# A change to a kernel

A Trainium2 kernel in raw Bass. Each change is traced through the code before it is run; then its result is given, and at the end why.

## The inputs

From the reference program:

~~~python
kernel_name = 'mk_decoder_postln_d1_seqx_r4_e0d5b6'
~~~

The reference program's inputs, by name, type and shape:

~~~text
x: float32 [2, 1024, 256]
ctx_1024: float32 [2, 77, 256]
mask_BxSxS2_ik1: int32 [2, 1024, 77]
L0_attn_Wq: float32 [256, 256]
L0_attn_Wk: float32 [256, 256]
L0_attn_Wv: float32 [256, 256]
L0_xattn_Wq: float32 [256, 256]
L0_xattn_bq: float32 [256]
L0_xattn_Wk: float32 [256, 256]
L0_xattn_bk: float32 [256]
L0_xattn_Wv: float32 [256, 256]
L0_xattn_bv: float32 [256]
L0_xattn_Wo: float32 [256, 256]
L0_xattn_bo: float32 [256]
L0_ffn_Wg: float32 [256, 8]
L0_ffn_bg: float32 [8]
L0_ffn_W1: float32 [8, 256, 512]
L0_ffn_b1: float32 [8, 512]
L0_ffn_W2: float32 [8, 512, 256]
L0_ffn_b2: float32 [8, 256]
L0_ffn_gamma: float32 [256]
L0_ffn_beta: float32 [256]
~~~

## The kernel

This version passes the check below. Parts that the changes do not touch are left out, as marked.

~~~python
from contextlib import ExitStack
import concourse.bass as bass
from concourse import mybir
ALU = mybir.AluOpType
ACT = mybir.ActivationFunctionType
AX_X = mybir.AxisListType.X
F32 = mybir.dt.float32
BF16 = mybir.dt.bfloat16
I32 = mybir.dt.int32
U32 = mybir.dt.uint32
P = 128
B, S, D = 2, 1024, 256
# ... lines 13 to 15 left out
NT = B * S // P
# ... lines 17 to 55 left out
HT = NT // 2
# ... lines 57 to 62 left out
def build(nc, t):
    with ExitStack() as ctx:
# ... lines 65 to 81 left out
        before = sb("before", [P, P])
# ... lines 83 to 104 left out
        spot = sb("spot", [P, HT, NE])
        spots = sb("spots", [P, 2, HT, NE])
# ... lines 107 to 109 left out
        fill = sb("fill", [P, NE, 8])
# ... lines 111 to 177 left out
        yg = sb("yg", [P, HT, 2, D])
# ... lines 179 to 196 left out
        chain, root_wanted, root_done = map(sem, ("chain", "root_wanted", "root_done"))
# ... lines 198 to 215 left out
        chosen_done, ranks_ready, row_done, tab_done = map(sem, ("chosen_done", "ranks_ready", "row_done", "tab_done"))
# ... lines 217 to 221 left out
        yg_loaded = [sem(f"yg_loaded{i}") for i in range(HT)]
# ... lines 223 to 232 left out
        RANKS = [bank[3][:, c:c + (HT + 1) * NE].rearrange("p (n e) -> p n e", e=NE) for c in (FREE, 128)]
# ... lines 234 to 243 left out
        def _(sp):
# ... lines 245 to 322 left out
            def load_block(m):
                h, i = m // HB, m % HB
                if i == 0:
                    sp.wait_ge(scattered[h], 16 * 2 * HT)
# ... lines 327 to 358 left out
        def _(pe):
# ... lines 360 to 452 left out
            def turn_x1(g):
# ... lines 454 to 457 left out
                elif g == 1:
                    pe.wait_ge(o_normed, UNITS + 1)
                elif g > 1:
# ... lines 461 to 471 left out
            def scores2(n, half):
# ... lines 473 to 475 left out
                if half == 0:
# ... lines 477 to 480 left out
                    elif n == 11:
                        pe.wait_ge(logits_taken, 1)
                    elif n == NT - 1:
# ... lines 484 to 539 left out
            def logits2(g):
# ... lines 541 to 543 left out
                elif g:
# ... lines 545 to 550 left out
            def rank(g):
# ... lines 552 to 557 left out
                for i in range(4):
                    n = 4 * (g % 2) + i
                    pe.matmul(RANKS[h][:, n, :], before16[:, :], chosen[:, 4 * g + i, :], start=(n == 0), stop=True, skip_group_check=True)
                    later = chosen[:, 4 * g + i:4 * g + i + 1, :].to_broadcast([P, HT - n, NE])
                    mm = pe.matmul(RANKS[h][:, n + 1:HT + 1, :], ones16[:, :], later, start=(n == 0), stop=True, skip_group_check=True)
# ... lines 563 to 574 left out
            def unit(it, k, last):
                u = it * 4 + k
                def ahead(i):
                    if i < STEPS:
                        scores(u, k, i)
                    elif not (last and k == 3):
# ... lines 581 to 597 left out
                for m in range(KT):
# ... lines 599 to 612 left out
                    if last and k == 3:
                        if m == 0:
                            turn_x1(0)
                        elif m == 1:
# ... lines 617 to 619 left out
                        elif m in START2:
# ... lines 621 to 700 left out
            for m in range(BLOCKS):
# ... lines 702 to 708 left out
                elif m == 3:
                    logits2(TG - 1)
                elif m == 5:
# ... lines 712 to 714 left out
        def _(dve):
# ... lines 716 to 788 left out
            def add_attention(tiles):
                marks = {}
                for n in list(tiles) + [None]:
# ... lines 792 to 841 left out
            def top_two(g):
                tiles = slice(4 * g, 4 * g + 4)
                dve.wait_ge(logits_ready, g + 1)
                dve.tensor_tensor(logits[:, tiles, :], LOGITS[g].rearrange("p (n e) -> p n e", e=NE),
# ... lines 846 to 853 left out
                link(dve.tensor_copy(topf[:, tiles, :], topi[:, tiles, :]))
                for j in range(2):
                    pk = dve.tensor_tensor(pick[:, j, tiles, :], iota[:, 0:NE].rearrange("p (o e) -> p o e", o=1).to_broadcast([P, 4, NE]),
                                           topf[:, tiles, j:j + 1].to_broadcast([P, 4, NE]), ALU.is_equal)
                link(pk)
                dve.tensor_tensor(chosen[:, tiles, :], pick[:, 0, tiles, :], pick[:, 1, tiles, :], ALU.add).then_inc(chosen_done, 1)
            def place(h):
                tiles = slice(HT * h, HT * h + HT)
                count, ends, starts = (blocks[:, i, :] for i in range(3))
                total = RANKS[h][:, HT, :]
                dve.wait_ge(ranks_ready, 2 * h + 2)
                link(dve.tensor_tensor(fill[:, :, :], total.rearrange("p (e o) -> p e o", o=1).to_broadcast([P, NE, 8]),
                                       efull[:, :].rearrange("p (o j) -> p o j", o=1).to_broadcast([P, NE, 8]), ALU.is_gt))
                link(dve.tensor_reduce(count, fill[:, :, :], AX_X, ALU.add))
                link(dve.tensor_tensor(fill[:, :, :], upto[:, :, :], count.rearrange("p (o e) -> p o e", o=1).to_broadcast([P, NE, NE]), ALU.mult))
                link(dve.tensor_reduce(ends, fill[:, :, :], AX_X, ALU.add))
                link(dve.tensor_tensor(starts, ends, count, ALU.subtract))
                link(dve.scalar_tensor_tensor(spot[:, :, :], starts.rearrange("p (o e) -> p o e", o=1).to_broadcast([P, HT, NE]), float(P),
                                              RANKS[h][:, 0:HT, :], ALU.mult, ALU.add))
                for j in range(2):
                    ml = dve.tensor_tensor(spots[:, j, :, :], pick[:, j, tiles, :], spot[:, :, :], ALU.mult)
                link(ml)
                link(dve.tensor_reduce(rowf[:, :, tiles], spots[:, :, :, :], AX_X, ALU.add))
                dve.tensor_copy(rowof[:, :, tiles], rowf[:, :, tiles]).then_inc(row_done, 1)
                link(dve.tensor_tensor(past[:, :, :], ends[:, 0:NE - 1].rearrange("p (o e) -> p o e", o=1).to_broadcast([P, HB, NE - 1]),
                                       iota[:, 0:HB].rearrange("p (i o) -> p i o", o=1).to_broadcast([P, HB, NE - 1]), ALU.is_le))
                link(dve.tensor_reduce(table[:, :], past[:, :, :], AX_X, ALU.add))
                dve.tensor_copy(tab[:, h, :], table[:, :]).then_inc(tab_done, 1)
                dve.tensor_tensor(gw[:, tiles, 0], top[:, tiles, 1], top[:, tiles, 0], ALU.subtract).then_inc(gap_done, 1)
            def weigh(h):
                tiles = slice(HT * h, HT * h + HT)
                dve.wait_ge(gap_exp, h + 1)
                link(dve.tensor_scalar(gw[:, tiles, 3], gw[:, tiles, 1], 1.0, None, ALU.add))
                link(dve.reciprocal(gw[:, tiles, 2], gw[:, tiles, 3]))
                link(dve.tensor_tensor(gw[:, tiles, 3], gw[:, tiles, 1], gw[:, tiles, 2], ALU.mult))
# ... lines 889 to 897 left out
                dve.wait_ge(hh_done, m + 1)
                dve.tensor_tensor(hl[:, m % 2, :, :], hid[:, m % 2, :, :], hh[:, m % 2, :, :], ALU.subtract).then_inc(hl_done, 1)
            def keep_y(m):
                h, i = m // HB, m % HB
                e = dve.value_load(tab[0:1, h, i:i + 1], min_val=0, max_val=NE - 1)
                dve.wait_ge(y_ready, m + 1)
                if m == 0:
                    dve.wait_ge(b2_loaded, 16)
                if m >= YB:
                    dve.wait_ge(ys_stored[m % YB], 16 * (m // YB))
                dve.tensor_tensor(ysb[:, m % YB, :], bank[Y_BANK[m % 2]][:, 0:D],
                                  b2[:, bass.ds(e, 1), :].rearrange("p o d -> p (o d)"), ALU.add).then_inc(y_done, 1)
            def mix(g):
                h = g // 2
                for n in range(4 * g, 4 * g + 4):
                    dve.wait_ge(yg_loaded[n % HT], 32 * h + 32)
                    ins = dve.scalar_tensor_tensor(acc[:, n, :], yg[:, n % HT, 0, :], gw[:, n, 2:3], xres[:, n, :], ALU.mult, ALU.add)
                link(ins)
                for n in range(4 * g, 4 * g + 4):
                    ins = dve.scalar_tensor_tensor(acc[:, n, :], yg[:, n % HT, 1, :], gw[:, n, 3:4], acc[:, n, :], ALU.mult, ALU.add)
                ins.then_inc(mixed, 1)
                dve.wait_ge(mixed, g + 1)
                group_stats(g)
            def normalise(u):
                sums = bank[7].rearrange("p (q j c) -> p q j c", q=4, c=VW)
                dve.wait_ge(o_turned, u + 2)
                dve.reciprocal(rden[:, :].rearrange("p (q j) -> p q j", q=4), sums[:, :, :, HD]).then_inc(o_recip, 1)
                dve.wait_ge(o_recip, u + 1)
                inv = rden[:, :].rearrange("p (q j o) -> p q j o", q=4, o=1).to_broadcast([P, 4, GH, HD])
                dst = attn[:, u // 4, u % 4, :, :].rearrange("p q (j d) -> p q j d", d=HD)
                dve.tensor_tensor(dst, sums[:, :, :, 0:HD], inv, ALU.mult).then_inc(o_normed, 1)
            def unit(it, k, last):
                u = it * 4 + k
                if last and k == 3:
                    normalise(u - 1)
                else:
                    for p in range(AHEAD, 16):
                        reduce_max(u + 1, k + 1, p)
                        if p == AHEAD + 2 and u:
                            normalise(u - 1)
                    negate(u + 1, k + 1)
                if last and k == 2:
                    keep_negrows(u + 1, k + 1)
                elif not (last and k == 3):
                    for p in range(AHEAD):
                        reduce_max(u + 2, k + 2, p)
                        if p == 0:
                            keep_negrows(u + 1, k + 1)
                if last and k == 3:
                    dve.wait_ge(mask_step, MASK_STEPS)
                    take(0)
                    take(1)
                    sum_probs(0)
                    take(2)
                    norm_x1(1)
                    sum_probs(1)
                if last and k == 2:
                    dve.wait_ge(loaded["late_loaded"], 16 * LATE)
                    dve.wait_ge(v_done, V_JOBS)
                    dve.wait_ge(o_normed, 2 * KT // 2 + 1)
                    link(add_attention(range(KT)))
                    moments(0, KT)
                    norm_x1(0)
            for it in range(3):
                for k in range(4):
                    unit(it, k, False)
            for k in range(4):
                unit(3, k, True)
            normalise(UNITS - 1)
            for n in range(NT):
                g, i = n // 4, n % 4
                for m in DIVIDED[i]:
                    if 1 < n + m < NT:
                        sum_probs(n + m)
                if n == 4:
                    root_moments(KT, NT)
                    norm_x1(2)
                if i == 0 and g:
                    bn = residual2(g - 1)
                if n + FAR < NT:
# ... lines 978 to 985 stand in the diff
                        link(bn)
                        start_moments(KT, NT)
                if i == 3 and g == 1:
                    norm_x1(3)
                if n - 1 in NORM2:
                    j = NORM2.index(n - 1)
                    root_moments(4 * j, 4 * j + 4)
                    norm_x2(j)
                if n in NORM2:
# ... lines 995 to 1000 stand in the diff
            bn = residual2(TG - 1)
            link(bn)
            start_moments(NT - 4, NT)
            def group_stats(g):
                for n in range(4 * g, 4 * g + 4):
                    dve.bn_stats(stats[:, n, :], acc[:, n, :]).then_inc(stat_done, 1)
            def await_moments(k, g):
                if g < TG - 1:
                    dve.wait_ge(mom_done, MOMENTS.index((k, g)) + 1)
                else:
                    dve.wait_ge(stat_done, 4 * ORDER.index((k, g)) + 4)
                    moments(4 * g, 4 * g + 4)
            def first_norm(g):
                await_moments(0, g)
                dve.wait_ge(xb_done, g + 1)
                tiles = range(4 * g, 4 * g + 4)
                for n in tiles:
                    ins = dve.scalar_tensor_tensor(acc[:, n, :], acc[:, n, :], lnv[:, MEAN, n:n + 1], rows["gamma"][:, :], ALU.subtract, ALU.mult)
                link(ins)
                for n in tiles:
                    ins = dve.scalar_tensor_tensor(acc[:, n, :], acc[:, n, :], lnv[:, RSTD, n:n + 1], xres[:, n, :], ALU.mult, ALU.add)
                link(ins)
                group_stats(g)
            def last_norm(g):
                await_moments(1, g)
                for n in range(4 * g, 4 * g + 4):
                    dve.tensor_scalar(acc[:, n, :], acc[:, n, :], lnv[:, MEAN, n:n + 1], lnv[:, RSTD, n:n + 1],
                                      ALU.subtract, ALU.mult).then_inc(last_done, 1)
            for m in range(BLOCKS):
                split_hidden(m)
                if m:
                    keep_y(m - 1)
                if m == 0:
                    root_moments(NT - 4, NT)
                    norm_x2(TG - 1)
                    weigh(0)
                elif m == 3:
                    low_x2(TG - 1)
                elif m == 4:
                    top_two(TG - 1)
                elif m == 6:
                    place(1)
                elif m == 8:
                    weigh(1)
                for g in range(2):
                    if m == MIX[g]:
                        mix(g)
                    if m == FIRST[g]:
                        first_norm(g)
            keep_y(BLOCKS - 1)
            for g in (2, 3):
                mix(g)
            for g in (2, 3):
                first_norm(g)
            last_norm(TG - 1)
        @block.scalar
        def _(act):
            def high(n):
                act.wait_ge(qk_ready, n + 1)
                if n >= 3:
                    act.wait_ge(parts_stored[n % 3], 48 * (n // 3))
                act.activation(parts[:, n % 3, 0, :], bank[QK_BANK[n]], ACT.Copy).then_inc(hi_done, 1)
            def keep_values(m):
                act.wait_ge(v_ready, m + 1)
                g, pair = m // 2, m % 2
                for i in range(2):
                    tile = 4 * g + 2 * pair + i
                    b, kt = tile // KT, tile % KT
                    cp = act.activation(v_all[:, b * NG:(b + 1) * NG, kt, :, 0:HD],
                                        bank[V_BANK[m]][:, i * D:(i + 1) * D].rearrange("p (g j d) -> p g j d", g=NG, d=HD), ACT.Copy)
                cp.then_inc(v_done, 1)
            soon = [(w_in[n][:, :, :], t[n].rearrange("(c p) n -> p c n", p=P)) for n in ("cwk", "cwv")]
            soon += [(ctxT[:, :, :], t["ctxT"].rearrange("(c p) n -> p c n", p=P)),
                     (block8[:, :], t["block8"]), (iota[:, :], t["iota"]),
                     (cbq[:, :], t["cbq"].rearrange("(h p) -> p h", p=P)), (cbk[:, :], t["cbk"].rearrange("(h p) -> p h", p=P)),
                     (wg[:, :, :], t["wg"].rearrange("(c p) n -> p c n", p=P)),
                     (bg[:, :], t["bg"].rearrange("(o n) -> o n", o=1).to_broadcast([P, NE]))]
            soon += [(rows[n][:, :], t[n].rearrange("(o n) -> o n", o=1).to_broadcast([P, D])) for n in ("cbv", "cbo", "gamma", "beta")]
            assert len(soon) == SOON
            with nc.allow_non_contiguous_dma(reason="small bias vectors go over the partitions"):
# ... lines 1081 to 1149 left out
            def unit(it, k, last):
                u = it * 4 + k
                for i in range(2, STEPS):
                    exps(u, k, i)
                    if last and k == 3:
                        if i == 5:
                            keep_x1T(0)
                        elif i == 9:
                            keep_q2(0)
                        elif i == 4 * START2[1] + 5:
                            exp2(0)
                        elif i == 4 * START2[2] + 5:
# ... lines 1162 to 1202 left out
            def exp_gap(h):
                act.wait_ge(gap_done, h + 1)
                act.activation(gw[:, HT * h:HT * h + HT, 1], gw[:, HT * h:HT * h + HT, 0], ACT.Exp).then_inc(gap_exp, 1)
# ... lines 1206 to 1214 left out
            for m in range(BLOCKS):
# ... lines 1216 to 1220 left out
                elif m == 7:
# ... lines 1222 to 1226 left out
        @block.gpsimd
        def _(pool):
            pool.memset(v_all[:, :, :, :, HD:HD + 1], 1.0).then_inc(v_zeroed, 1)
            pool.wait_ge(v_zeroed, 1)
            pool.memset(v_all[:, :, :, :, HD + 1:VW], 0.0).then_inc(v_zeroed, 1)
            pool.wait_ge(v_zeroed, 2)
            for i in range(2):
                pool.memset(kstack[i][MAXROW:P, :, :], 1.0).then_inc(ones_set, 1)
                pool.wait_ge(ones_set, i + 1)
            pool.memset(zeros[:, :], 0.0).then_inc(zeros_set, 1)
            pool.memset(credit[:, 0:1], 0.0).then_inc(max_taken, 2)
            pool.wait_ge(max_taken, 2)
            pool.memset(credit[:, 1:2], 0.0).then_inc(probs_ready, 2)
            pool.wait_ge(probs_ready, 2)
            pool.memset(credit[:, 2:3], 0.0).then_inc(probs_used, PR)
            pool.wait_ge(probs_used, PR)
            pool.wait_ge(loaded["const_loaded"], 16)
            pool.tensor_copy(ident16[:, :], ident[:, :]).then_inc(ones_set, 1)
            for i, (s_, k_) in enumerate(((o_copied, 1), (o_turned, 1), (o_normed, 1))):
                pool.wait_ge(ones_set, 3 + i)
                pool.memset(credit[:, 3:4], 0.0).then_inc(s_, k_)
                pool.wait_ge(s_, k_)
                pool.memset(credit[:, 4:5], 0.0).then_inc(ones_set, 1)
            count = [0]
            def step(ins):
                ins.then_inc(mask_step, 1)
                count[0] += 1
                pool.wait_ge(mask_step, count[0])
            step(pool.memset(one[:, :], 1.0))
            step(pool.memset(power[:, :], -0.5))
            step(pool.memset(vbd[:, :, :, :, :], 0.0))
            pool.memset(ones16[:, :], 1.0).then_inc(constants_done, 1)
            pool.memset(credit[:, 5:6], 0.0).then_inc(v2_zeroed, 1)
            pool.wait_ge(loaded["late_loaded"], 16 * LATE)
            pool.tensor_copy(before16[:, :], before[:, :]).then_inc(constants_done, 1)
            step(pool.tensor_scalar(cap[:, :, :], maski[:, :, :], 0.0, -NO_CAP, ALU.is_equal, ALU.mult))
            step(pool.tensor_scalar(cap[:, :, :], cap[:, :, :], NO_CAP, MASKED, ALU.add, ALU.add))
            pool.wait_ge(k2_done, 1)
            for b in range(B):
                for half in range(2):
                    step(pool.tensor_tensor(kbd[:, b, half, :, :],
                                            k2T[:, half, b * SC:(b + 1) * SC].rearrange("p (o s) -> p o s", o=1).to_broadcast([P, 8, SC]),
                                            block8[:, :].rearrange("p (h o) -> p h o", o=1).to_broadcast([P, 8, SC]), ALU.mult))
            assert count[0] == MASK_STEPS
            def fill_sorted(h, i):
                lo, hi = i * HB // FILLS, (i + 1) * HB // FILLS
                pool.dma_start(xs[h].rearrange("(p r) c -> p r c", p=P)[:, lo:hi, :],
                               zeros[:, :].bitcast(BF16)[:, 0:2 * D].rearrange("p (o c) -> p o c", o=1).to_broadcast([P, hi - lo, 2 * D])).then_inc(filled[h], 16)
            WEIGHTS = ((w1raw, w1two, t["w1"].rearrange("e (c p) f -> e p c f", p=P), w1d),
                       (w2raw, w2two, t["w2"].rearrange("e (c p) f -> e p c f", p=P), w2d))
            def fetch_weights(e, k):
                raw, two, src, dst = WEIGHTS[k]
                pool.dma_start(raw[:, :].rearrange("p (c f) -> p c f", c=src.shape[2]), src[e]).then_inc(w_fetched[k], 16)
            def split_weights(e, k):
                raw, two, src, dst = WEIGHTS[k]
                m = 2 * e + k
                pool.wait_ge(w_fetched[k], 16 * e + 16)
                if e:
                    pool.wait_ge(w_stored[k], 16 * e)
                pool.tensor_copy(two[:, 0, :], raw[:, :]).then_inc(w_split, 1)
                pool.wait_ge(w_split, 2 * m + 1)
                pool.tensor_tensor(two[:, 1, :], raw[:, :], two[:, 0, :], ALU.subtract).then_inc(w_split, 1)
                pool.wait_ge(w_split, 2 * m + 2)
                pool.dma_start(dst[:, e, :], two[:, :, :].rearrange("p h n -> p (h n)")).then_inc(w_stored[k], 16)
            pool.wait_ge(v_done, V_JOBS)
            pool.wait_ge(qk_ready, QK_JOBS)
            pool.wait_ge(zeros_set, 1)
            for k in range(2):
                fetch_weights(0, k)
            for e in range(NE):
                fill_sorted(e // FILLS, e % FILLS)
                for k in range(2):
                    split_weights(e, k)
                    if e + 1 < NE:
                        fetch_weights(e + 1, k)
            for h in range(2):
                pool.wait_ge(filled[h], 16 * FILLS)
            def root(k, lo, hi):
                pool.wait_ge(root_wanted, k)
                pool.tensor_tensor(lnv[:, 5, lo:hi], lnv[:, 1, lo:hi], power[:, lo:hi], ALU.pow).then_inc(root_done, 1)
# ... lines 1307 to 1316 stand in the diff
            def over_heads(v):
                return v.rearrange("p (h o) -> p h o", o=1).to_broadcast([P, H, SC])
            def shift(n):
                pool.wait_ge(s2_max, n + 1)
                sc = sc2[:, n % SR, :, :]
                pool.tensor_tensor(sc, sc, over_heads(max2[:, n % SR, :]), ALU.subtract).then_inc(s2_shifted, 1)
            def divide(n):
                pool.wait_ge(s2_recip, n + 1)
                sc = sc2[:, n % SR, :, :]
                pool.tensor_tensor(sc, sc, over_heads(inv2[:, n % SR, :]), ALU.mult).then_inc(p2_done, 1)
            root(1, 0, KT)
            for n in range(4):
                add_bias2(n)
            shift(0)
            shift(1)
            divide(0)
            shift(2)
            divide(1)
            for n in range(NT):
                g, i = n // 4, n % 4
                for m in DIVIDED[i]:
                    if 1 < n + m < NT:
                        divide(n + m)
                if n + FAR < NT:
                    shift(n + FAR)
                if n == 3:
                    root(2, KT, NT)
                if n in NORM2:
                    j = NORM2.index(n)
# ... lines 1346 to 1353 stand in the diff
                for i in range(HT):
                    n = HT * h + i
                    if h and i % 4 == 0:
                        pool.wait_ge(mixed, i // 4 + 1)
                    for j in range(2):
                        pool.indirect_dma_start(yg[:, i, j, :], None, ys[h], bass.IndirectOffsetOnAxis(ap=rowof[:, j, n:n + 1], axis=0)).then_inc(yg_loaded[i], 16)
            def add_beta(g):
                pool.wait_ge(mixed, g + 1)
# ... lines 1362 to 1369 stand in the diff
                ins.then_inc(pool_chain, 1)
                links[0] += 1
                pool.wait_ge(pool_chain, links[0])
            def moments(k, g):
                lo, hi = 4 * g, 4 * g + 4
                mean, var, rstd, a, b, root_ = (lnv[:, i, lo:hi] for i in range(6))
                me, ve, mo, vo = (stats[:, lo:hi, i] for i in (1, 2, 4, 5))
                pool.wait_ge(stat_done, 4 * ORDER.index((k, g)) + 4)
                link(pool.tensor_tensor(mean, me, mo, ALU.add))
                link(pool.tensor_tensor(a, me, mo, ALU.subtract))
                link(pool.tensor_tensor(b, ve, vo, ALU.add))
                link(pool.tensor_scalar(mean, mean, 0.5, None, ALU.mult))
                link(pool.tensor_tensor(a, a, a, ALU.mult))
                link(pool.tensor_scalar(b, b, 1.0 / D, EPS, ALU.mult, ALU.add))
                link(pool.tensor_scalar(a, a, 0.25, None, ALU.mult))
                link(pool.tensor_tensor(var, a, b, ALU.add))
                link(pool.tensor_tensor(root_, var, power[:, lo:hi], ALU.pow))
                link(pool.tensor_tensor(a, root_, root_, ALU.mult))
                link(pool.tensor_tensor(a, a, var, ALU.mult))
                link(pool.tensor_scalar(a, a, -0.5, 1.5, ALU.mult, ALU.add))
                rs = pool.tensor_tensor(rstd, a, root_, ALU.mult)
                if k == 0:
                    rs.then_inc(mom_done, 1)
                else:
                    link(rs)
                    link(pool.tensor_tensor(a, mean, rstd, ALU.mult))
                    pool.tensor_scalar(lnv[:, 6, lo:hi], a, -1.0, None, ALU.mult).then_inc(mom_done, 1)
            for k, g in MOMENTS:
                if (k, g) == (0, 2):
                    gather(1)
                if (k, g) == (1, TG - 2):
                    root(7, NT - 4, NT)
                    add_beta(3)
                moments(k, g)
                if k == 0:
                    add_beta(g)
            root(8, NT - 4, NT)
def kernel(**inputs):
    import numpy as np
    import concourse.bacc as bacc
    from concourse.bass_utils import run_bass_kernel_spmd as run
    x = np.ascontiguousarray(inputs["x"]).reshape(B * S, D)
    def a(name):
        return np.ascontiguousarray(inputs[name])
    arrays = {
        "ctxT": np.ascontiguousarray(a("ctx_1024").reshape(B * SC, D).T), "mask": a("mask_BxSxS2_ik1").reshape(B * S, SC),
        "cwq": a("L0_xattn_Wq"), "cwk": a("L0_xattn_Wk"), "cwv": a("L0_xattn_Wv"), "cwo": a("L0_xattn_Wo"),
        "cbq": a("L0_xattn_bq"), "cbk": a("L0_xattn_bk"), "cbv": a("L0_xattn_bv"), "cbo": a("L0_xattn_bo"),
        "wg": a("L0_ffn_Wg"), "bg": a("L0_ffn_bg"), "w1": a("L0_ffn_W1"), "b1": a("L0_ffn_b1"),
        "w2": a("L0_ffn_W2"), "b2": a("L0_ffn_b2"), "gamma": a("L0_ffn_gamma"), "beta": a("L0_ffn_beta"),
        "x": x, "xT": np.ascontiguousarray(x.T),
        "wqT": np.ascontiguousarray(np.asarray(inputs["L0_attn_Wq"]).T),
        "wkT": np.ascontiguousarray(np.asarray(inputs["L0_attn_Wk"]).T),
        "wvT": np.ascontiguousarray(np.asarray(inputs["L0_attn_Wv"]).T),
        "ident": np.eye(P, dtype=np.float32),
        "block8": np.repeat(np.eye(8, dtype=np.float32), HD, axis=0),
        "iota": np.tile(np.arange(HB, dtype=np.float32), (P, 1)),
        "before": np.triu(np.ones((P, P), np.float32), 1),
    }
    nc = bacc.Bacc("TRN2", target_bir_lowering=False, num_devices=1)
    t = {n: nc.dram_tensor(f"in_{n}", a.shape, mybir.dt.from_np(a.dtype), kind="ExternalInput").ap() for n, a in arrays.items()}
    t["out"] = nc.dram_tensor("out_y", (B * S, D), F32, kind="ExternalOutput").ap()
    build(nc, t)
    r = run(nc, [{f"in_{n}": a for n, a in arrays.items()}], core_ids=[0])
    return r.results[0]["out_y"].reshape(B, S, D)
~~~

## The check

Each version is built for the chip and then run in the instruction-level simulator with its race detector on. The run must end, and the outputs must be finite and agree with the reference within bounds. A version can fail by a data race, a semaphore race, a deadlock, NaN or inf, wrong values, a read of memory that it has not written, or a refusal by the build. The simulator fills memory that was never written with NaN and refuses most reads of bytes that still belong to an earlier tile.

## Change 1, to the kernel above

~~~diff
--- before.py
+++ after.py
@@ -978,8 +978,6 @@
                     take(n + FAR)
                 if n + FAR in (10, 14):
                     top_two((n + FAR - 10) // 4)
-                if n == NT - 3:
-                    place(0)
                 if n < 4:
                     bn = add_attention(range(KT + 2 * n, KT + 2 * n + 2))
                     if n == 3:
@@ -995,6 +993,8 @@
                     j = NORM2.index(n)
                     link(bn)
                     start_moments(4 * j, 4 * j + 4)
+                if n == NT - 4:
+                    place(0)
                 if i == 3 and g:
                     low_x2(g - 1)
             top_two(TG - 2)
@@ -1307,10 +1307,10 @@
             def add_bias2(n):
                 pool.wait_ge(x1_done, n // 4 * 4 + 4)
                 pool.tensor_tensor(xres[:, n, :], x1[:, n % 4, :], rows["cbo"][:, :], ALU.add).then_inc(x1b_done, 1)
-            def scatter(g):
-                h = g // 2
+            def scatter(tiles):
+                h = tiles[0] // HT
                 pool.wait_ge(row_done, h + 1)
-                for n in range(4 * g, 4 * g + 4):
+                for n in tiles:
                     pool.wait_ge(xlow_done, n + 1)
                     for j in range(2):
                         pool.indirect_dma_start(xs[h], bass.IndirectOffsetOnAxis(ap=rowof[:, j, n:n + 1], axis=0), xrow[:, n, :], None).then_inc(scattered[h], 16)
@@ -1346,8 +1346,10 @@
                     root(3 + j, 4 * j, 4 * j + 4)
                 if n + 4 < NT:
                     add_bias2(n + 4)
-                if n in (NT - 2, NT - 1):
-                    scatter(n - (NT - 2))
+                if n == NT - 4:
+                    scatter(range(0, 2))
+                elif n == NT - 3:
+                    scatter(range(2, HT))
             def gather(h):
                 for i in range(YB):
                     pool.wait_ge(ys_stored[i], 16 * len(range(i, (h + 1) * HB, YB)))
@@ -1362,8 +1364,7 @@
                 pool.tensor_tensor(xres[:, 4 * g:4 * g + 4, :], xres[:, 4 * g:4 * g + 4, :],
                                    rows["beta"][:, :].rearrange("p (o d) -> p o d", o=1).to_broadcast([P, 4, D]), ALU.add).then_inc(xb_done, 1)
             root(6, NT - 4, NT)
-            for g in (2, 3):
-                scatter(g)
+            scatter(range(HT, NT))
             gather(0)
             links = [0]
             def link(ins):
~~~

### Trace

1. The diff, hunk by hunk.
   - Vector, `place(0)` leaves the head of trip n == NT-3 (13). It touches `ranks_ready`, `row_done`, `tab_done`, `gap_done`, `chain`, RANKS[0] in bank 3, `fill`, `spot`, `spots`, `rowf`, `rowof`, `gw`.
   - Vector, `place(0)` enters trip n == NT-4 (12), after the NORM2 block and before `low_x2`.
   - Pool, `scatter(g)` becomes `scatter(tiles)`, with `h = tiles[0] // HT`. It touches `row_done`, `xlow_done`, `scattered`, `xrow`, `rowof`, `xs`.
   - Pool, the calls at n = 14 and 15 become range(0,2) at n = 12 and range(2,8) at n = 13.
   - Pool, the loop over g = 2, 3 becomes `scatter(range(HT, NT))`.

2. Tile counts. NT = 2·1024/128 = 16 and HT = 8. Old g = 0,1 covered tiles 0..7 of xs[0]; g = 2,3 covered 8..15 of xs[1]. New: range(0,2) gives h = 0, range(2,8) gives 2//8 = 0, range(8,16) gives 8//8 = 1. Each tile issues two DMAs of 16, so `scattered[h]` ends at 8·2·16 = 256. `sp.wait_ge(scattered[h], 16 * 2 * HT)` wants 256. The count closes.

3. Names. The old function took g and no call with a group number is left among the printed calls. A range can be indexed and iterated. The indirect DMA keeps its operands and stays on the Pool queue, where indirect DMA belongs. No tile is added, so no space question arises.

4. Are the rows ready when Pool asks? Trip 12 waits `row_done` ≥ 1 and `xlow_done` ≥ 1, 2; trip 13 waits 3..8. Vector calls `low_x2(g - 1)` at n = 7 (group 0), n = 11 (group 1) and n = 15 (group 2). Its body is left out, but its group numbering with `low_x2(TG - 1)` at the end gives four tiles per call. Tiles 0..7 are therefore issued by trip 11, one trip before `place(0)`. No wait needs trip 15's call.

5. Does `place(0)` follow both of its groups? The prologue `take(0)`, `take(1)`, `take(2)` with `take(n + FAR)` gives FAR = 3. `top_two` runs when n+3 is 10 or 14, so at n = 7 for group 0 and n = 11 for group 1. `place(0)` at the end of n = 12 reads `pick[:, j, 0:8, :]` and `top` for tiles 0..7, all produced by then. Its wait is `ranks_ready` ≥ 2. `top_two(2)` comes only after the loop, so `chosen_done` and the third rank cannot be mixed in.

6. Is a same-engine read of `pick` held? `link(pk)` sits on the second of the two writes, and the final add of `top_two` increments `chosen_done`. `place` reads after `ranks_ready`, which requires the PE rank that reads `chosen`. The omitted rank lines hold the wait on `chosen_done`, but this order is not altered by the move.

7. Does the move cross a deferred `link`? `bn = residual2(2)` is taken at n = 12 and `link(bn)` comes later, at the trip in NORM2. `link` (body left out) appears to tie an increment to `ins` and then wait. If `place(0)` stood between them, bn's increment could stand in for one of `place`'s own. The values of NORM2 are left out. Group 2's start must fall at 12, 13 or 14, since `norm_x2` runs one trip later and `low_x2(2)` is at 15. With 13 or 14, the passing code would have had `place(0)` (head of trip 13) between bn and its link as well, with the same crossing. The surviving value is 12. There `link(bn)` and `start_moments(8, 12)` both precede the new call. With 12 the crossing is absent.

8. Does Vector's normalisation now wait on a blocked Pool? At n = 12 Vector does `start_moments`, then `place(0)`, and at n = 13 `root_moments`. Pool at n = 12 runs `root(3 + j, ...)` before the new scatter. So the root is answered before Pool stops on `row_done`, and Vector signals the root before stopping on `ranks_ready`. Moved above the root, the scatter would delay it, but it stands below.

9. Is there a cycle through softmax? Pool's trip 12 issues `divide(12 + m)` and `shift(15)` before its scatter. Vector's trip 12 issues its `sum_probs`, `residual2(2)` and `take(15)` before `place(0)`. These need nothing from Pool's trip 13. What is now behind the block is, on Vector, `sum_probs(13 + m)`, and on Pool the divides of trip 13. A cycle needs PE to put rank(1) behind an operation that consumes one of those probabilities.

10. Testing that. The PE trip that calls rank(1) is left out, so the closure is not printed. The neighbours bound it. The prologue sums and divides tiles 0 and 1, and the test `1 < n + m < NT` makes the loop begin at tile 2. The divides thus run ahead of the trip number, though DIVIDED itself is left out. Rank(1) was also issued ahead of any PE use of `norm_x2(2)`, since the old `place(0)` preceded that in trip 13. The new wait removes one trip of slack on Vector and two on Pool. Nothing printed makes PE consume a trip 13 divide before the rank, but this remains the open place.

11. Does Pool's block stall Activation? The exponentials up to tile 15 need `shift(15)`, already issued. `exp_gap(0)` gets `gap_done` earlier than before, and an earlier count only satisfies its wait sooner.

12. PSUM bank 3. `place` reads RANKS[0] after `ranks_ready` ≥ 2. The Trainium skill warns that two engines on one bank and quadrant collide even at different columns. PE's queue is unaltered, and the read starts sooner behind the same completion signal. The next printed RANKS writes, for h = 1, need `chosen` from `top_two(2)`, which follows `place(0)` on Vector. Other users of bank 3 are in lines left out; the printed order opens no new pair.

13. Reuse of buffers. `fill`, `spot` and `spots` are next written by `place(1)` at m = 6 of the block loop. `rowof` tiles 0..7 are written once, before `row_done`, and Pool reads them after that wait. The second half writes tiles 8..15. `xrow[:, n, :]` has its own slice per tile, guarded by `xlow_done`.

14. xs[0] itself. The zero fill is waited with `pool.wait_ge(filled[h], 16 * FILLS)` for both halves before the softmax loop, so no fill write remains in flight when the earlier scatter begins. The two scatter calls rely on distinct row numbers, as before, and the reader takes the full count of 256.

15. Weighing. Counts, rows, roots and fills close. The riskiest new access is Pool's read of `rowof` in trip 12, closed by `pool.wait_ge(row_done, h + 1)` against the copy that carries `row_done`. The remaining risk is a deadlock through the unseen position of rank(1), ahead of a chain crossing. The printed lines favour a pass.

Verdict before the run: it passes the check (chance of passing: 71 in 100).

### Result

The version passed the check. It also gave the right result on a Trainium2 chip.

## Why change 1 passed

A near version failed with a data race:

~~~text
RaceCondition: Single-core race (core 0)
READ(fill) without proper synchronization with prior op WRITE(fill) which is DVE instruction #602, but this READ is only synchronized with DVE instructions through #600.
Prior Instruction I-13119 : DVE TensorTensor wait:S[ranks_ready]>=2 out=[dt.float32@fill_set:[[64, 128], [1, 64]]] in=[dt.float32@quad_set+1920:[[2048, 128], [1, 8], [0, 8]], dt.float32@efull_set:[[8, 128], [0, 8], [1, 8]]] op=AluOpType.is_gt  update:S[chain]++1
Current Instruction I-13121 : DVE TensorReduce wait:S[chain]>=65 out=[dt.float32@blocks_set:[[24, 128], [1, 8]]] in=[dt.float32@fill_set:[[64, 128], [8, 8], [1, 8]]] op=AluOpType.add axis=AxisListType.X  update:S[chain]++1
~~~

From that version to this one:

~~~diff
--- before.py
+++ after.py
@@ -979,6 +979,4 @@
                 if n + FAR in (10, 14):
                     top_two((n + FAR - 10) // 4)
-                if n == NT - 4:
-                    place(0)
                 if n < 4:
                     bn = add_attention(range(KT + 2 * n, KT + 2 * n + 2))
@@ -996,4 +994,6 @@
                     link(bn)
                     start_moments(4 * j, 4 * j + 4)
+                if n == NT - 4:
+                    place(0)
                 if i == 3 and g:
                     low_x2(g - 1)
~~~

The call most easily misplaced is `place(0)` relative to `link(bn)`. In trip 12 `bn = residual2(g - 1)` issues group 2's statistics, and the increment of `chain` is attached to that earlier instruction only when `link(bn)` is reached. `place` makes its own `link` calls on `chain`, and a threshold of that kind does not say which instruction raised the count.

The near version had `if n == NT - 4:` with `place(0)` ahead of the NORM2 block. Its first link gave the reduce of `fill` the wait `S[chain]>=65`. The later `link(bn)` put one more increment on an instruction already ahead of the `fill` write, so 65 could be reached without that write. The message fits: the write is DVE instruction #602, while the read is synchronized only through #600. The message does not name #600.

Here `link(bn)` and `start_moments(4 * j, 4 * j + 4)` come first, so `bn` is counted and waited for before `place(0)` links anything. The deciding rule, from the code and the message, is that counted links must be made in issue order. The Trainium skill adds that the DRAIN alone does not make a same-engine read after write safe. The near version on a chip: not run.

The trace in hindsight. Step 7 decided it: it asked whether `bn`'s increment could stand in for one of `place`'s, and closed it with `link(bn)` standing before the new call. It rested on the left-out body of `link` and on NORM2, inferred as 12 from the passing code; the near message agrees with that. Step 15 put the `rowof` read and a deadlock ahead of this crossing, though the crossing is where the near version broke.

The counts hold: 8·2·16 = 256, and `low_x2` at trips 7 and 11 covers tiles 0 to 7. Steps 9 and 10 left open where PE issues rank(1), a left-out line; the passing run settles that no deadlock arose there. Step 12 left other bank 3 users unseen; the run and the correct chip result showed no fault from them.

To carry over. When a block that makes counted `link` waits is moved, check that no earlier instruction still awaits its own `link` on the same semaphore. An increment attached late to an earlier instruction can meet the moved block's wait.
